# A change to a kernel

A Trainium2 kernel in raw Bass. Each change is traced through the code before it is run; then its result is given, and at the end why.

## The inputs

The reference program's inputs, by name, type and shape:

~~~text
x: float32 [8, 64, 256]
ctx_1024: float32 [8, 1024, 256]
mask_BxSxS2_ik1: int32 [8, 64, 1024]
L0_xattn_w_q: float32 [256, 256]
L0_xattn_w_k: float32 [256, 256]
L0_xattn_w_v: float32 [256, 256]
L0_xattn_w_o: float32 [256, 256]
L0_xattn_b_q: float32 [256]
L0_xattn_b_k: float32 [256]
L0_xattn_b_v: float32 [256]
L0_xattn_b_o: float32 [256]
L0_attn_log_dt: float32 [256, 1]
L0_attn_inv_w_real: float32 [256, 16]
L0_attn_w_imaginary: float32 [256, 16]
L0_attn_B: float32 [256, 16, 2]
L0_attn_P: float32 [1, 256, 16, 2]
L0_attn_C: float32 [256, 16, 2]
L0_attn_D: float32 [256]
L0_ffn_keys: float32 [16, 256]
L0_ffn_w1: float32 [16, 1024, 256]
L0_ffn_b1: float32 [16, 1024]
L0_ffn_w2: float32 [16, 256, 1024]
L0_ffn_b2: float32 [16, 256]
L0_ffn_rw: float32 [16, 256]
L0_ffn_rb: float32 [16]
L1_xattn_gamma: float32 [256]
L1_xattn_beta: float32 [256]
L1_attn_W_in: float32 [1024, 256]
L1_attn_W_out: float32 [256, 512]
L1_attn_W_sB: float32 [16, 512]
L1_attn_W_sC: float32 [16, 512]
L1_attn_W_sD1: float32 [128, 512]
L1_attn_W_sD2: float32 [512, 128]
L1_attn_conv_w: float32 [512, 1, 4]
L1_attn_conv_b: float32 [512]
L1_attn_A_param: float32 [512, 16]
L1_attn_D_param: float32 [512]
L1_ffn_gate_w: float32 [8, 256]
L1_ffn_wg: float32 [8, 128, 256]
L1_ffn_wu: float32 [8, 128, 256]
L1_ffn_wd: float32 [8, 256, 128]
L1_ffn_sg: float32 [128, 256]
L1_ffn_su: float32 [128, 256]
L1_ffn_sd: float32 [256, 128]
~~~

## The kernel

This version passes the check below. Parts that the changes do not touch are left out, as marked.

~~~python
from contextlib import ExitStack
import concourse.bass as bass
import numpy as np
from concourse import mybir
F32 = mybir.dt.float32
F32R = mybir.dt.float32r
I32 = mybir.dt.int32
ACT = mybir.ActivationFunctionType
ALU = mybir.AluOpType
AX = mybir.AxisListType
P = 128
B, S, D = 8, 64, 256
KEYS = 1024
TOK = B * S
TC = TOK // P
DC = D // P
KC = KEYS // P
HEADS, DH = 16, 16
HPC = HEADS // DC
PAIRS, PAIR_W = HPC // 2, 2 * DH
EPS = 1e-5
NSTATE, MODES = 16, 5
E0, TOP0, F0 = 16, 4, 1024
FC = F0 // P
E1, TOP1 = 9, 2
ROUTED1 = E1 - 1
DI, DISCR, KER = 512, 128, 4
CC = DI // P
NEG = -9000000000000000.0
EW = 2 * DC * F0
UNITS = FC
# ... lines 32 to 38 stand in the diff
GROUPS = NSTATE // GS
FB = 3
LAYERS = 6
Q_BANKS, FIRST_BANKS = (2, 3, 5, 6), (4, 7)
KEYS_AT, VALUES_AT, NEXT_KEYS_AT = (0, 2), (1, 3, 5, 7), (4, 6)
EARLY = 2
UNITS1 = CC * GROUPS
HELD_BANKS, Y_BANK, GATE_BANK, B_BANKS, C_BANK = (0, 2), 2, 3, (6, 3), 7
EARLY_IN = 1
X1_BANKS = (4, 5)
UP_BANKS, DOWN_BANKS, TURN_BANK = (0, 1, 7), (4, 5), 6
EARLY_BANKS, ROUTE_BANKS = (7, 6, 7, 7), (7, 6, 7, 6)
LOGIT_BANKS, SQUARE_BANK = (2, 4, 5, 0), 1
STACKS = D // 64
STAGE_AT, PHASE_AT, PLAN_END = 51 * 1024, 83 * 1024, 207 * 1024
def columns(widths):
    at, out = 0, {}
    for name, width in widths:
        out[name] = (at, at + width)
        at += width
    return out, at
FIRST, FIRST_W = columns([("wq", DC * 2 * D), ("bq", STACKS), ("wk", DC * D), ("bk", DC), ("wv", DC * D)])
TABLE, TABLE_W = columns([
    ("ident", P), ("quad", 4), ("pick", PAIR_W), ("before0", E0 * E0),
    ("before1", ROUTED1 * ROUTED1), ("ar", MODES), ("ai", MODES), ("cr", MODES), ("ci", MODES),
    ("alpha", B * MODES), ("beta", B * MODES), ("ones", P), ("minus_half", TC), ("minus_one", DC * MODES)])
LATER, LATER_W = columns([
    ("wo", DC * D), ("log_dt", DC), ("inv_w", DC * NSTATE), ("w_im", DC * NSTATE), ("B", DC * NSTATE * 2),
    ("P", DC * NSTATE * 2), ("C", DC * NSTATE * 2), ("D", DC), ("keys", DC * E0), ("rw", DC * E0),
    ("b1", E0 * FC), ("w_in", DC * 2 * DI), ("w_sbc", CC * 2 * NSTATE), ("w_sd1", CC * DISCR), ("w_sd2", DI),
    ("conv_w", CC * KER), ("conv_b", CC), ("a_param", CC * NSTATE), ("d_param", CC), ("w_out", CC * D),
    ("gate_w", DC * ROUTED1)])
ROWS, ROWS_W = columns([("bv", D), ("bo", D), ("gamma", D), ("beta", D), ("rb", E0)])
def part(tile, layout, name):
    a, b = layout[name]
    return tile[:, a:b]
class Order:
    def __init__(self, eng, sem):
        self.eng, self.sem, self.count = eng, sem, 0
    def mark(self, ins):
        self.count += 1
        ins.then_inc(self.sem, 1)
    def settle(self):
        self.eng.wait_ge(self.sem, self.count)
    def step(self, ins):
        self.mark(ins)
        self.settle()
def over(ap, n, axis):
    ap = ap.unsqueeze(axis)
    shape = list(ap.shape)
    shape[axis] = n
    return ap.broadcast_to(shape)
def build(nc, d, out):
    ctx = ExitStack()
    with ctx:
        names = set()
        def sem(name):
            assert name not in names
            names.add(name)
            return ctx.enter_context(nc.semaphore(name))
        base = -(-nc.sbuf_base // 64) * 64
        place = {"common": base, "stage": base + STAGE_AT, "phase": base + PHASE_AT}
# ... lines 101 to 162 left out
        y_tile = [sb("phase", f"y_tile{k}", [P, D]) for k in range(YB)]
# ... lines 164 to 182 left out
        hot_meta = sb("phase", "hot_meta", [P, HOT, 1 + E0])
        over_gate = sb("phase", "over_gate", [P, OVER])
        spare = sb("phase", "spare", [P, TILES])
        token_f = sb("phase", "token_f", [P, TILES])
        token = sb("phase", "token", [P, TILES], I32)
# ... lines 188 to 190 left out
        x_rows = sb("phase", "x_rows", [P, TILES - HOT, XW])
        hot = [sb("phase", f"hot{i}", [P, TC, P]) for i in range(HOT)]
# ... lines 193 to 201 left out
        zero = sb("common", "zero", [P, TILES * XW // Z_PARTS])
# ... lines 203 to 218 left out
        x_slots = nc.dram_tensor("x_slots", (TILES * P, XW), F32, kind="Internal").ap()
# ... lines 220 to 231 left out
        probsT2.append(sb("phase", "probsT21", [P, KC, P]))
        place["phase"] = top
        place["stage"] = base + STAGE_AT
        Bbc = sb("phase", "Bbc", [P, NSTATE, TOK])
        Cbc = sb("phase", "Cbc", [P, NSTATE, TOK])
        a_pad = sb("phase", "a_pad", [P, CC, B, S + KER - 1])
        aT = sb("phase", "aT", [P, CC, TOK])
        gT = sb("phase", "gT", [P, CC, TOK])
        delta = sb("phase", "delta", [P, CC, TOK])
        drive = sb("phase", "drive", [P, CC, TOK])
        conv_acc = sb("phase", "conv_acc", [P, CC, TOK])
        gated_sum = sb("phase", "gated_sum", [P, TOK])
        bc = sb("stage", "bc", [4 * NSTATE, TOK], F32R)
        two_hot = sb("stage", "two_hot", [4 * NSTATE, 2 * NSTATE], F32R)
        lowT = sb("stage", "lowT", [P, TOK])
        acc = lowT
        inject = [sb("stage", f"inject{k}", [P, GS, TOK]) for k in range(2)]
        shown = [sb("stage", f"shown{k}", [P, GS, TOK]) for k in range(2)]
        wf = [sb("phase", f"wf{k}", [P, 3 * D]) for k in range(FB)]
        place["phase"] = top
        f_hi = [sb("phase", f"f_hi{k}", [P, 3 * D], F32R) for k in range(FB)]
        f_lo = [sb("phase", f"f_lo{k}", [P, 3 * D], F32R) for k in range(FB)]
        x1_hi = sb("phase", "x1_hi", [P, DC, TOK], F32R)
        x1_lo = sb("phase", "x1_lo", [P, DC, TOK], F32R)
        act_f = [sb("phase", f"act_f{k}", [P, TOK]) for k in range(FB)]
        hid_f = [sb("phase", f"hid_f{k}", [P, TOK]) for k in range(FB)]
        hid_hi = [sb("phase", f"hid_hi{k}", [P, TOK], F32R) for k in range(FB)]
        hid_lo = [sb("phase", f"hid_lo{k}", [P, TOK], F32R) for k in range(FB)]
        logits1 = sb("phase", "logits1", [P, TC, ROUTED1])
        above1 = sb("phase", "above1", [P, TC, ROUTED1, ROUTED1])
        tied1 = sb("phase", "tied1", [P, TC, ROUTED1, ROUTED1])
        rank1 = sb("phase", "rank1", [P, TC, ROUTED1])
        best1 = sb("phase", "best1", [P, TC])
        gate1 = sb("phase", "gate1", [P, TC, E1])
        banks = ctx.enter_context(nc.psum_tensor("banks", [P, 8, 512], F32))
        def pb(i):
            return banks[:, i, :] if isinstance(i, int) else banks[:, bass.ds(i, 1), :].rearrange("p a n -> p (a n)")
        def two(i):
            return banks[:, 2 * i:2 * i + 2, :].rearrange("p a n -> p (a n)")
        loaded = {n: sem("loaded_" + n) for n in ("x", "first", "table", "later", "rows", "b2")}
        ctx_loaded = sem("ctx_loaded")
        raw_loaded = [sem(f"raw_loaded{k}") for k in range(WB)]
        stored = sem("stored")
        dve_step, pool_step = sem("dve_step"), sem("pool_step")
        stats_ready, moments_ready, var_ready, rstd_ready, xn_ready = (
            sem(n) for n in ("stats_ready", "moments_ready", "var_ready", "rstd_ready", "xn_ready"))
        pair_var_ready, pair_rstd_ready = sem("pair_var_ready"), sem("pair_rstd_ready")
        xt_done, xt0_ready, xt1_ready = sem("xt_done"), sem("xt0_ready"), sem("xt1_ready")
        q_done, q_hi_ready, q_lo_ready, heads_ready = sem("q_done"), sem("q_hi_ready"), sem("q_lo_ready"), sem("heads_ready")
        w_hi_ready, w_lo_ready, ctx_hi_ready, ctx_lo_ready = (
            sem(n) for n in ("w_hi_ready", "w_lo_ready", "ctx_hi_ready", "ctx_lo_ready"))
        proj_done, k_hi_ready, piece_taken = sem("proj_done"), sem("k_hi_ready"), sem("piece_taken")
        scores_done, raw_max, max_ready, exp_done = sem("scores_done"), sem("raw_max"), sem("max_ready"), sem("exp_done")
        t_done, pt0_ready, pt1_ready = sem("t_done"), sem("pt0_ready"), sem("pt1_ready")
        quarter_done, masked_ready, attn_ready = sem("quarter_done"), sem("masked_ready"), sem("attn_ready")
        inverted, diag_ready, spread_taken, tile_added = (
            sem(n) for n in ("inverted", "diag_ready", "spread_taken", "tile_added"))
        out_done, x_updated = sem("out_done"), sem("x_updated")
        s4_norm = sem("s4_norm")
        s4_exp, taps_ready = sem("s4_exp"), sem("taps_ready")
        conv_ready, silu_ready, back_done = sem("conv_ready"), sem("silu_ready"), sem("back_done")
        zeroed, sel_ready, counted, slots_ready, scattered = (
            sem(n) for n in ("zeroed", "sel_ready", "counted", "slots_ready", "scattered"))
        rows_turned, xT_ready, y_taken = (sem(n) for n in ("rows_turned", "xT_ready", "y_taken"))
        rows_loaded = [sem(f"rows_loaded{k}") for k in range(len(X_PIECES) - 1)]
        y_added = sem("y_added")
        gathered = [sem(f"gathered{t}") for t in range(TC)]
        keys_ready, logits_done, ssq_ready = sem("keys_ready"), sem("logits_done"), sem("ssq_ready")
        centred, gate_exp, gate_ready = sem("centred"), sem("gate_exp"), sem("gate_ready")
        gate_turned, gateT_ready, bias_done = (sem(n) for n in ("gate_turned", "gateT_ready", "bias_done"))
        up_done, gelu_done, down_done = sem("up_done"), sem("gelu_done"), sem("down_done")
        mask_loaded = sem("mask_loaded")
        ctxT2_loaded, ctxN2_loaded, wf_loaded = raw_loaded[1:], rows_loaded + [zeroed], [loaded[n] for n in ("x", "first", "table")]
        maskneg_ready, scores2_done, max2_ready, exp2_done = (
            sem(n) for n in ("maskneg_ready", "scores2_done", "max2_ready", "exp2_done"))
        turned2, left2_ready, right2_ready, mixed_done = (sem(n) for n in ("turned2", "left2_ready", "right2_ready", "mixed_done"))
        mixed_taken = sem("mixed_taken")
        early_turned, early_ready = sem("early_turned"), sem("early_ready")
        expa_ready, pads_ready, ag_done, a_ready, g_ready = (sem(n) for n in ("expa_ready", "pads_ready", "ag_done", "a_ready", "g_ready"))
        conv1_ready, a_silu, bc_done, bc_ready = (sem(n) for n in ("conv1_ready", "a_silu", "bc_done", "bc_ready"))
        low_done, low_ready, step_done, abs_ready, soft_ready, drive_ready = (
            sem(n) for n in ("low_done", "low_ready", "step_done", "abs_ready", "soft_ready", "drive_ready"))
        soft_taken, relu_ready, cut_ready = (sem(n) for n in ("soft_taken", "relu_ready", "cut_ready"))
        Bbc_done, Cbc_done = (sem(n) for n in ("Bbc_done", "Cbc_done"))
        Bbc_ready = [sem(f"Bbc{s}_ready") for s in range(GS)]
        Cbc_ready = [sem(f"Cbc{s}_ready") for s in range(GS)]
        decay_ready, inject_ready, scanned, shown_ready, shown_used, y_ready, gated_ready = (
            sem(n) for n in ("decay_ready", "inject_ready", "scanned", "shown_ready", "shown_used", "y_ready", "gated_ready"))
        gates_done = sem("gates_done")
        bc_hi_ready, two_hot_ready, first_tap, exp_soft, projected = (
            sem(n) for n in ("bc_hi_ready", "two_hot_ready", "first_tap", "exp_soft", "projected"))
        out1_done = sem("out1_done")
        logits1_done, centred1, gate1_exp, gate1_ready = (sem(n) for n in ("logits1_done", "centred1", "gate1_exp", "gate1_ready"))
        f_hi_ready, f_lo_ready, x1_hi_ready, x1_lo_ready, gu_done, gu_free, silu1_ready, hid_ready = (
            sem(n) for n in ("f_hi_ready", "f_lo_ready", "x1_hi_ready", "x1_lo_ready", "gu_done", "gu_free", "silu1_ready", "hid_ready"))
        hid_hi_ready, hid_lo_ready, down1_done, combined1 = (
            sem(n) for n in ("hid_hi_ready", "hid_lo_ready", "down1_done", "combined1"))
        def starts(m):
            return delta[:, m, :].rearrange("p (b s) -> p b s", b=B)[:, :, 0:1]
        def raw_loads(k):
            return 16 * len(range(k, TILES, WB))
        def norm_of(k, t):
            return TC * (k - 1) + t + 1
        def piece_at(b, step, last=False):
            return 8 * b + (3 + step - sum(last and step > at for at in NEXT_KEYS_AT))
        block = ctx.enter_context(nc.Block())
        @block.sync
        def _(sp):
            sp.dma_start(X[:], d["x"].rearrange("(c p) n -> p c n", p=P)).then_inc(loaded["x"], 16)
            sp.dma_start(table[:], d["table"]).then_inc(loaded["table"], 16)
            sp.dma_start(first[:], d["first"]).then_inc(loaded["first"], 16)
            sp.dma_start(ctx_raw[:], d["ctxT"][0]).then_inc(ctx_loaded, 16)
            sp.dma_start(rows[:], d["rows"]).then_inc(loaded["rows"], 16)
            sp.dma_start(later[:], d["later"]).then_inc(loaded["later"], 16)
            sp.dma_start(b2[:], d["b2"]).then_inc(loaded["b2"], 16)
            with sp.Fori(0, B - 1) as n:
                sp.wait_ge(ctx_lo_ready, DC * n + DC)
                sp.dma_start(ctx_raw[:], d["ctxT"][bass.ds(n + 1, 1)].rearrange("a p c n -> p (a c) n")).then_inc(ctx_loaded, 16)
            def expert(i):
                if i < E0:
                    of = d["w0"][i]
                else:
                    if i == E0:
                        sp.wait_ge(slots_ready, 2)
                    e = sp.value_load(owner[0:1, i - E0:i - E0 + 1], min_val=0, max_val=E0 - 1)
                    of = d["w0"][bass.ds(e, 1)].rearrange("a p n -> p (a n)")
                sp.dma_start(raw[i % WB][:], of).then_inc(raw_loaded[i % WB], 16)
            def context_T(p):
                sp.dma_start(ctxT2[p][:], d["ctxT"][2 * p:2 * p + 2].rearrange("b p c n -> p b c n"))\
                    .then_inc(ctxT2_loaded[p], 16)
            def context_N(p):
# ... lines 363 to 380 left out
            sp.wait_ge(down_done, UNITS)
# ... lines 382 to 384 left out
            for k, (a, b) in enumerate(zip(X_PIECES, X_PIECES[1:])):
                if k == 1:
                    sp.dma_start(hot_meta[:], by_row[:, 0:HOT, D:XW]).then_inc(rows_loaded[1], 16)
                sp.dma_start(x_rows[:, a - HOT:b - HOT, :], by_row[:, a:b, :]).then_inc(rows_loaded[k], 16)
            for i in range(TILES):
                sp.wait_ge(down_done, UNITS * (i + 1))
                if i and i + WB < TILES:
                    expert(i + WB)
                if i >= TILES - WB and i < TILES - 1:
                    p, normal = divmod(i - (TILES - WB), 2)
                    (context_N if normal else context_T)(p)
            sp.wait_ge(y_added, 16 * TILES)
# ... lines 397 to 415 left out
        def _(pool):
# ... lines 417 to 558 left out
                        tt(s4l[k][:, :, c, :], over(Z[k][:, :, c], B, 1),
                           part(table, TABLE, name).rearrange("p (l m) -> p l m", l=B), mul)
                tt(s4l[0][:], s4l[0][:], s4l[1][:], add)
                for m in range(1, MODES):
                    tt(s4l[0][:, :, :, 0], s4l[0][:, :, :, 0], s4l[0][:, :, :, m], add)
                order.step(nc.gpsimd.tensor_copy(taps[:], s4l[0][:, :, :, 0]))
                nc.gpsimd.tensor_tensor(taps[:, 0, :], taps[:, 0, :], part(later, LATER, "D"), add).then_inc(taps_ready, 1)
            pool.wait_ge(loaded["table"], 16)
            for t in range(TC):
                rstd_of(1, t)
            for j, n in enumerate(("wk", "wv")):
                pool.wait_ge(w_hi_ready, j + 1)
                nc.gpsimd.tensor_tensor(w_kv[j][1][:], part(first, FIRST, n).rearrange("p (c n) -> p c n", c=DC),
                                        w_kv[j][0][:].bitcast(F32), ALU.subtract).then_inc(w_lo_ready, 1)
            context_low(0, 0)
            split_heads(0)
            taps_parts = filter_taps()
            next(taps_parts)
            context_low(1, 1)
            diagonals(0, 0)
            split_heads(1)
            next(taps_parts)
            for b in range(1, B - 1):
                diagonals(b - 1, 1)
                next(taps_parts)
                context_low(b + 1, (b + 1) % 2)
                diagonals(b, 0)
                split_heads(b + 1)
            diagonals(B - 2, 1)
            next(taps_parts)
            for _ in taps_parts:
                pass
            for t in range(TC - 1):
                rstd_of(2, t)
            diagonals(B - 1, 0)
            diagonals(B - 1, 1)
            rstd_of(2, TC - 1)
            pool.wait_ge(x_updated, 1)
            nc.gpsimd.memset(zero[:], 0.0).then_inc(pads_ready, 1)
            keys3 = part(later, LATER, "keys").rearrange("p (c e) -> p c e", c=DC)
            rw3 = part(later, LATER, "rw").rearrange("p (c e) -> p c e", c=DC)
            order.step(nc.gpsimd.tensor_tensor(key_sum[:], keys3, keys3, ALU.add))
            nc.gpsimd.tensor_tensor(key_sum[:], key_sum[:], rw3, ALU.add).then_inc(keys_ready, 1)
            order.step(nc.gpsimd.tensor_tensor(key_sq[:], keys3, keys3, ALU.mult))
            nc.gpsimd.tensor_scalar(key_sq[:], key_sq[:], -1.0, 0.0, ALU.mult, ALU.add).then_inc(keys_ready, 1)
            for t in range(TC):
                rstd_of(3, t)
            pool.wait_ge(zeroed, 32)
            pool.wait_ge(slots_ready, 1)
            pool.wait_ge(gate_ready, 1)
            for t in range(TC):
                for j in range(TOP0):
                    k = TOP0 * t + j
                    nc.gpsimd.indirect_dma_start(x_slots, bass.IndirectOffsetOnAxis(slots[:, k:k + 1], 0), x_ext[:, t, :], None)\
                        .then_inc(scattered, 16)
            def mask_term(p):
                pool.wait_ge(mask_loaded, 16 * TC)
                nc.gpsimd.tensor_scalar(mask[p][:].bitcast(F32), mask[p][:], 0, NEG * 16, ALU.is_equal, ALU.mult)\
                    .then_inc(maskneg_ready, 1)
            def rstd_of_pair(p):
                pool.wait_ge(pair_var_ready, p + 1)
                nc.gpsimd.tensor_tensor(stat2[:, p, 3:4], stat2[:, p, 2:3], part(table, TABLE, "minus_half")[:, 0:1], ALU.pow)\
                    .then_inc(pair_rstd_ready, 1)
            def add_rows(i):
                pool.wait_ge(y_taken, i + 1)
                if i:
                    pool.wait_ge(y_added, 16 * i)
                nc.gpsimd.indirect_dma_start(x_added, bass.IndirectOffsetOnAxis(token[:, i:i + 1], 0), y_tile[i % YB][:], None,
                                             compute_op=ALU.add).then_inc(y_added, 16)
            for i in range(TILES):
                add_rows(i)
                if i < TC:
                    mask_term(i)
            for t in range(TC):
                rstd_of(4, t)
            for p in range(TC):
                rstd_of_pair(p)
                rstd_of(5, p)
            pool.wait_ge(x_updated, 4)
            nc.gpsimd.memset(a_pad[:, :, :, 0:KER - 1], 0.0).then_inc(pads_ready, 1)
            def injected(m):
                for g in range(GROUPS):
                    n = GROUPS * m + g
                    if m == 0:
                        for ready in Bbc_ready:
                            pool.wait_ge(ready, g + 1)
                    if g == 0:
                        pool.wait_ge(drive_ready, m + 1)
                    if n >= 2:
                        pool.wait_ge(scanned, n - 1)
                    nc.gpsimd.tensor_tensor(inject[g % 2][:], Bbc[:, GS * g:GS * (g + 1), :],
                                            over(drive[:, m, :], GS, 1), ALU.mult).then_inc(inject_ready, 1)
                    if g == GROUPS // 2 and m + 1 < CC:
                        step_end(m + 1)
            def step_end(m):
                pool.wait_ge(soft_ready, CC)
                pool.wait_ge(relu_ready, CC)
                nc.gpsimd.tensor_tensor(delta[:, m, :], delta[:, m, :], drive[:, m, :], ALU.add).then_inc(soft_taken, 1)
                pool.wait_ge(soft_taken, m + 1)
                nc.gpsimd.tensor_tensor(drive[:, m, :], delta[:, m, :], aT[:, m, :], ALU.mult).then_inc(drive_ready, 1)
                pool.wait_ge(drive_ready, m + 1)
                nc.gpsimd.memset(starts(m), 0.0).then_inc(cut_ready, 1)
            pool.wait_ge(a_silu, CC)
            for m in range(CC):
                injected(m)
            def split_low1(n):
                for k in range(FB):
                    pool.wait_ge(f_hi_ready, FB * n + (k + 1))
                    nc.gpsimd.tensor_tensor(f_lo[k][:], wf[k][:], f_hi[k][:].bitcast(F32), ALU.subtract).then_inc(f_lo_ready, 1)
            for t in range(TC):
                rstd_of(6, t)
            split_low1(0)
            with pool.Fori(1, E1 // FB) as n:
                split_low1(n)
        @block.scalar
        def _(act):
            def transposed(k):
                act.wait_ge(xt_done, 2 * k - 1)
                nc.scalar.activation(xnT[:, 0, :], pb(0), ACT.Copy).then_inc(xt0_ready, 1)
            def token_high(k, in_banks, to, ready, low_ready):
                for c in range(DC):
                    act.wait_ge(xt_done, 2 * k - 5 + c)
                    nc.scalar.activation(to[:, c, :], pb(in_banks[c]), ACT.Copy).then_inc(ready, 1)
                act.wait_ge(low_ready, 1)
                nc.scalar.activation(xnT[:, 0, :], pb(in_banks[0]), ACT.Copy).then_inc(xt0_ready, 1)
            def context_high(b, k):
                act.wait_ge(ctx_loaded, 16 * b + 16)
                for c in range(DC):
                    nc.scalar.activation(ctx_hi[k][:, c, :], ctx_raw[:, c, :], ACT.Copy).then_inc(ctx_hi_ready, 1)
# ... lines 688 to 751 left out
            for i in range(TILES):
                if i < E0:
                    at = UNITS * i
                else:
                    if i == E0:
                        act.wait_ge(slots_ready, 2)
                    at = act.value_load(owner[0:1, i - E0:i - E0 + 1], min_val=0, max_val=E0 - 1) * UNITS
                for u in range(UNITS):
                    n = UNITS * i + u
# ... lines 761 to 895 left out
        def _(dve):
# ... lines 897 to 1036 left out
            order.mark(nc.vector.tensor_scalar(by_tile[:], inc[:, 0:E0], float(P), None, ALU.mult))
            order.mark(nc.vector.tensor_scalar(first_row[:], inc[:, 0:E0], float(P), -float(P), ALU.mult, ALU.add))
            order.mark(nc.vector.tensor_scalar(over_row[:], inc[:, 0:E0], -float(P), float(P * E0), ALU.mult, ALU.add))
            order.mark(nc.vector.memset(earlier[:, 0:1], 0.0))
# ... lines 1041 to 1044 left out
            order.mark(nc.vector.tensor_scalar(x_ext[:, :, D], x_ext[:, :, D], here[:], None, ALU.add))
            order.mark(nc.vector.memset(picked[:], 0.0))
            order.mark(nc.vector.memset(restart[:], 1.0))
            order.step(nc.vector.memset(afresh[:], 1.0))
            order.mark(nc.vector.memset(restart[:, :, 0:1], 0.0))
            order.mark(nc.vector.memset(afresh[:, :, 0:1], 0.0))
# ... lines 1051 to 1053 left out
            for c in range(DC):
                order.step(nc.vector.tensor_scalar(conv[0][:, c, :], xnT[:, c, :], taps[:, 0, c:c + 1], None, ALU.mult))
                for l in range(1, B):
                    later_cols = conv[0][:, c, l * S:TOK]
                    ins = nc.vector.scalar_tensor_tensor(later_cols, xnT[:, c, 0:TOK - l * S], taps[:, l, c:c + 1],
# ... lines 1059 to 1084 left out
            def router():
                dve.wait_ge(logits_done, 1)
                order.step(nc.vector.tensor_tensor(rb[:], pb(SQUARE_BANK)[:, 0:E0], part(rows, ROWS, "rb"), ALU.add))
                for t in range(TC):
# ... lines 1089 to 1092 left out
                    order.mark(nc.vector.max(largest[:, t, :], logits[:, t, :]))
                order.settle()
                least = over(largest[:, :, TOP0 - 1], E0, 2)
                order.mark(nc.vector.tensor_tensor(above[:], logits[:], least, ALU.is_gt))
                order.step(nc.vector.tensor_tensor(tied[:], logits[:], least, ALU.is_equal))
                order.mark(nc.vector.tensor_reduce(more[:], above[:], AX.X, ALU.add))
# ... lines 1099 to 1102 left out
                order.mark(nc.vector.tensor_tensor(sel[:], above[:], tied[:], ALU.add))
                dve.wait_ge(sel_ready, 1)
                nc.vector.tensor_tensor_scan(flat(passed[:]), flat(afresh[:]), flat(picked[:]), 0.0, ALU.mult, ALU.add)                    .then_inc(sel_ready, 1)
                order.settle()
            def centre():
                nc.vector.tensor_tensor(logits[:], logits[:], over(largest[:, :, 0], E0, 2), ALU.subtract).then_inc(centred, 1)
            def count_within():
                order.step(nc.vector.tensor_tensor_scan(flat(nth[:]), flat(restart[:]), flat(sel[:]), 0.0, ALU.mult, ALU.add))
                order.step(nc.vector.tensor_tensor(nth[:], nth[:], sel[:], ALU.mult))
                order.mark(nc.vector.tensor_tensor(chosen[:], over(nth[:], TOP0, 2),
                                                   over(over(inc[:, 0:TOP0], TC, 1), E0, 3), ALU.is_equal))
            def one_hot(i):
                nc.vector.tensor_tensor(hot[i][:], over(pos[:, :, i], P, 2), over(inc[:], TC, 1), ALU.is_equal).then_inc(sel_ready, 1)
            def place_rows():
                dve.wait_ge(counted, 1)
                found = pb(3)[:, 0:E0 * (TC + 1)].rearrange("p (e t) -> p t e", t=TC + 1)
                before, total = found[:, 0:TC, :], found[:, TC, :]
                order.step(nc.vector.scalar_tensor_tensor(pos[:], before, 1.0, sel[:], ALU.add, ALU.mult))
                one_hot(0)
                gates()
                order.mark(nc.vector.tensor_tensor(slot[:], before, over(first_row[:], TC, 1), ALU.add))
                order.step(nc.vector.tensor_tensor(past[:], over(total, TOP0 - 1, 2), over(by_tile[:, 0:TOP0 - 1], E0, 1), ALU.is_gt))
                order.step(nc.vector.tensor_reduce(extra[:], past[:], AX.X, ALU.add))
                order.step(nc.vector.tensor_tensor_scan(extra_sum[:], unit[:, 0:E0], extra[:], 0.0, ALU.mult, ALU.add))
                order.step(nc.vector.tensor_tensor(shift[:], extra_sum[:], extra[:], ALU.subtract))
                order.step(nc.vector.scalar_tensor_tensor(shift[:], shift[:], float(P), over_row[:], ALU.mult, ALU.add))
                order.step(nc.vector.scalar_tensor_tensor(shifted[:], before, float(P), over(shift[:], TC, 1), ALU.is_ge, ALU.mult))
                order.step(nc.vector.tensor_tensor(slot[:], slot[:], shifted[:], ALU.add))
                order.step(nc.vector.tensor_tensor(chosen[:], chosen[:], over(slot[:], TOP0, 2), ALU.mult))
                order.step(nc.vector.tensor_reduce(slot_f[:], chosen[:], AX.X, ALU.add))
                nc.vector.tensor_copy(slots[:], slot_f[:].rearrange("p t j -> p (t j)")).then_inc(slots_ready, 1)
            def owners():
                order.step(nc.vector.tensor_tensor(ended[:], over(extra_sum[:], OVER, 1), over(inc[:, 0:OVER], E0, 2), ALU.is_lt))
                order.step(nc.vector.tensor_reduce(owner_f[:], ended[:], AX.X, ALU.add))
                order.step(nc.vector.tensor_scalar(owner_f[:], owner_f[:], float(E0 - 1), None, ALU.min))
                nc.vector.tensor_copy(owner[:], owner_f[0:1, :]).then_inc(slots_ready, 1)
                order.step(nc.vector.tensor_scalar(over_gate[:], owner_f[:], 1.0, None, ALU.add))
                order.step(nc.vector.tensor_tensor(owner_hot[:], over(over_gate[:], E0, 2), over(inc[:, 0:E0], OVER, 1), ALU.is_equal))
            def gates():
                dve.wait_ge(gate_exp, 1)
                order.step(nc.vector.tensor_tensor(gate[:], gate[:], sel[:], ALU.mult))
                order.step(nc.vector.tensor_reduce(best[:], gate[:], AX.X, ALU.add))
                order.step(nc.vector.reciprocal(best[:], best[:]))
                nc.vector.tensor_tensor(x_ext[:, :, D + 1:XW], gate[:], over(best[:], E0, 2), ALU.mult).then_inc(gate_ready, 1)
            def tokens_of(tiles, found):
                order.step(nc.vector.tensor_scalar(spare[:, tiles], found, 0.0, here[:], ALU.is_equal, ALU.mult))
                order.step(nc.vector.scalar_tensor_tensor(token_f[:, tiles], found, float(TOK), spare[:, tiles], ALU.add, ALU.add))
                order.step(nc.vector.tensor_copy(token[:, tiles], token_f[:, tiles]))
            def rows_arrive(k):
                if k == 1:
                    dve.wait_ge(rows_loaded[1], 32)
                    tokens_of(slice(0, HOT), hot_meta[:, :, 0])
                else:
                    dve.wait_ge(rows_loaded[k], 16)
                a, b = X_PIECES[k], X_PIECES[k + 1]
                tokens_of(slice(a, b), x_rows[:, a - HOT:b - HOT, D])
                if k == 2:
                    order.step(nc.vector.tensor_tensor(owner_hot[:], owner_hot[:], x_rows[:, E0 - HOT:TILES - HOT, D + 1:XW], ALU.mult))
                    order.step(nc.vector.tensor_reduce(over_gate[:], owner_hot[:], AX.X, ALU.add))
            def gate_at(i):
                if i < HOT:
                    return hot_meta[:, i, 1 + i:2 + i]
                if i < E0:
                    return x_rows[:, i - HOT, D + 1 + i:D + 2 + i]
                return over_gate[:, i - E0:i - E0 + 1]
            def take_rows(i):
                dve.wait_ge(rows_turned, i + 1)
                if i >= 2:
                    dve.wait_ge(up_done, UNITS * (i - 1))
                nc.vector.tensor_copy(xT[i % 2][:].rearrange("p c n -> p (c n)"), pb(TURN_BANK)[:, 0:DC * P]).then_inc(xT_ready, 1)
            def take_tile(i):
                dve.wait_ge(down_done, UNITS * (i + 1))
                if i >= YB:
                    dve.wait_ge(y_added, 16 * (i - YB + 1))
                y, o = y_tile[i % YB][:], pb(DOWN_BANKS[i % 2])[:, 0:D]
                if i < HOT - 1:
                    order.mark(nc.vector.tensor_copy(y, o))
                else:
                    nc.vector.tensor_scalar(y, o, gate_at(i), None, ALU.mult).then_inc(y_taken, 1)
            def weigh_tile(i):
                order.settle()
                nc.vector.tensor_scalar(y_tile[i][:], y_tile[i][:], gate_at(i), None, ALU.mult).then_inc(y_taken, 1)
            dve.wait_ge(x_updated, 2)
            layer_norm(3)
            router()
            count_within()
            centre()
            order.settle()
            place_rows()
            take_rows(0)
            for i in range(1, HOT):
                one_hot(i)
            owners()
            for i in range(TILES):
                if i + 1 < TILES:
                    take_rows(i + 1)
                if i == HOT - 1:
                    for k in range(len(X_PIECES) - 1):
                        rows_arrive(k)
                    for j in range(HOT - 1):
                        weigh_tile(j)
                if i == 3:
                    dve.wait_ge(bias_done, 1)
                    order.step(nc.vector.tensor_tensor(
                        X[:], X[:], banks[:, 2:4, :].rearrange("p a (t n) -> p (a t) n", n=D), ALU.add))
                take_tile(i)
            def arrive(t):
                dve.wait_ge(gathered[t], 16)
                order.step(nc.vector.tensor_tensor(X[:, t, :], X[:, t, :], x_sum[:, t, :], ALU.add))
                norm_begin(4, t)
            def greatest(p):
                k = p % 2
                dve.wait_ge(scores2_done, p + 1)
                dve.wait_ge(maskneg_ready, p + 1)
                if p >= 2:
                    dve.wait_ge(turned2, 2 * (p - 1))
                order.step(nc.vector.tensor_tensor(probs2[k][:], two(k), mask[p][:].bitcast(F32), ALU.add))
                order.step(nc.vector.tensor_reduce(stat2[:, p, 0:1], probs2[k][:], AX.X, ALU.max))
                nc.vector.tensor_scalar(stat2[:, p, 0:1], stat2[:, p, 0:1], -1.0 / 16, None, ALU.mult).then_inc(max2_ready, 1)
            def normalise(p):
                dve.wait_ge(exp2_done, p + 1)
                order.step(nc.vector.tensor_scalar(stat2[:, p, 1:2], stat2[:, p, 1:2], stat2[:, p, 1:2], EPS, ALU.mult, ALU.mult))
                raw, scaled = pb(6 + p % 2)[:, 0:D], xn[:, p, :]
                dve.wait_ge(mixed_done, p + 1)
                order.step(nc.vector.bn_stats(stats[:, p, :], raw))
                order.step(nc.vector.bn_aggr(moments[:, p, :], stats[:, p, :]))
                nc.vector.tensor_tensor(stat2[:, p, 2:3], moments[:, p, 1:2], stat2[:, p, 1:2], ALU.add).then_inc(pair_var_ready, 1)
                nc.vector.scalar_tensor_tensor(scaled, raw, moments[:, p, 0:1], part(rows, ROWS, "gamma"),
                                               ALU.subtract, ALU.mult).then_inc(mixed_taken, 1)
                dve.wait_ge(mixed_taken, p + 1)
                dve.wait_ge(pair_rstd_ready, p + 1)
                order.mark(nc.vector.scalar_tensor_tensor(X[:, p, :], scaled, stat2[:, p, 3:4], X[:, p, :], ALU.mult, ALU.add))
            def leave(p):
                order.settle()
                if p == TC - 1:
                    dve.sem_inc(x_updated, 1)
                norm_begin(5, p)
                norm_tile(5, p)
            arrive(0)
            for t in range(TC):
                if t + 1 < TC:
                    arrive(t + 1)
                norm_tile(4, t)
            dve.wait_ge(xn_ready, norm_of(4, TC - 1))
            order.mark(nc.vector.tensor_tensor(X[:], X[:], over(part(rows, ROWS, "beta"), TC, 1), ALU.add))
            dve.sem_inc(x_updated, 1)
# ... lines 1249 to 1258 left out
            for m in range(CC):
# ... lines 1260 to 1262 left out
                for k in range(KER - 1):
                    ins = nc.vector.scalar_tensor_tensor(y, a_pad[:, m, :, k:k + S], conv_w[:, m, k:k + 1], y, ALU.mult, ALU.add)
# ... lines 1265 to 1400 left out
        def _(pe):
# ... lines 1402 to 1548 left out
                pe.wait_ge(sel_ready, i + 3)
                if i:
                    pe.wait_ge(xT_ready, i)
                for c in range(DC):
                    for t in range(TC):
                        last = mm(pb(TURN_BANK)[:, c * P:(c + 1) * P], x_ext[:, t, c * P:(c + 1) * P], hot[i][:, t, :], t == 0, t == TC - 1)
                last.then_inc(rows_turned, 1)
            def turn_rows(i):
                if i < HOT:
                    return dispatch(i)
                if i in X_PIECES:
                    pe.wait_ge(rows_loaded[X_PIECES.index(i)], 32 if i == X_PIECES[1] else 16)
                if i:
                    pe.wait_ge(xT_ready, i)
                for c in range(DC):
                    last = nc.tensor.transpose(pb(TURN_BANK)[:, c * P:(c + 1) * P], x_rows[:, i - HOT, c * P:(c + 1) * P], ident)
                last.then_inc(rows_turned, 1)
            def up(n):
                i, u = divmod(n, UNITS)
                if u == 0:
                    pe.wait_ge(raw_loaded[i % WB], 16 * (i // WB + 1))
                    pe.wait_ge(xT_ready, i + 1)
                if n >= 3:
                    pe.wait_ge(gelu_done, n - 2)
                for c in range(DC):
                    at = c * F0 + u * P
                    last = mm(pb(UP_BANKS[n % 3])[:, 0:P], raw[i % WB][:, at:at + P], xT[i % 2][:, c, :], c == 0, c == DC - 1)
                last.then_inc(up_done, 1)
            def down(n):
                i, u = divmod(n, UNITS)
                pe.wait_ge(gelu_done, n + 1)
                if u == 0 and i >= 2:
                    pe.wait_ge(y_taken, i - 1)
                at = EW // 2 + u * D
                mm(pb(DOWN_BANKS[i % 2])[:, 0:D], mid[n % HB][:], raw[i % WB][:, at:at + D], u == 0, u == UNITS - 1).then_inc(down_done, 1)
            def count_rows():
                pe.wait_ge(sel_ready, 1)
                mm(pb(3)[:, 0:E0 * (TC + 1)], earlier[:, 0:P], picked[:, :, 1:TC + 2], True, False)
                pe.wait_ge(sel_ready, 2)
                mm(pb(3)[:, 0:E0 * (TC + 1)], ones, passed[:, :, 0:TC + 1], False, True).then_inc(counted, 1)
            def square_keys():
                pe.wait_ge(x_updated, 2)
                pe.wait_ge(keys_ready, 2)
                for c in range(DC):
                    last = mm(pb(SQUARE_BANK)[:, 0:E0], ones, key_sq[:, c, :], c == 0, c == DC - 1)
                last.then_inc(logits_done, 1)
            def route(t):
                pe.wait_ge(early_ready, t + 1)
                for c in range(DC):
                    last = mm(pb(LOGIT_BANKS[t])[:, 0:E0], xnT[:, c, t * P:(t + 1) * P], key_sum[:, c, :], c == 0, c == DC - 1)
                last.then_inc(logits_done, 1)
            square_keys()
            turn_tokens(3, 0, ROUTE_BANKS)
            turn_tokens(3, 1, ROUTE_BANKS)
            for t in range(TC):
                route(t)
                if t + 2 < TC:
                    turn_tokens(3, t + 2, ROUTE_BANKS)
            count_rows()
            turn_rows(0)
            up(0)
# ... lines 1610 to 1616 stand in the diff
                down(n)
                if i == 2 and u == 5:
                    pe.wait_ge(gate_ready, 1)
                    for t in range(TC):
                        last = nc.tensor.transpose(pb(3)[0:E0, t * P:(t + 1) * P], x_ext[:, t, D + 1:XW], ident)
                    last.then_inc(gate_turned, 1)
                if i == 3 and u == 2:
                    pe.wait_ge(gateT_ready, 1)
                    pe.wait_ge(loaded["b2"], 16)
                    for t in range(TC):
                        last = mm(pb(2 + t // 2)[:, (t % 2) * D:(t % 2 + 1) * D], gateT[:, t, :], b2[:], True, True)
                    last.then_inc(bias_done, 1)
            def score2(p):
                k = p % 2
                pe.wait_ge(ctxT2_loaded[p], raw_loads(p + 1) + 16)
                if p >= 2:
                    pe.wait_ge(max2_ready, p - 1)
                pe.wait_ge(early_ready, TC + p + 1)
                for half in range(2):
                    for c in range(DC):
                        for b in range(2):
                            last = mm(pb(2 * k + half)[64 * b:64 * b + 64, :], xnT[:, c, p * P + S * b:p * P + S * (b + 1)],
                                      ctxT2[p][:, b, c, half * 512:(half + 1) * 512], c == 0, c == DC - 1)
                last.then_inc(scores2_done, 1)
            def turn2(p):
                pe.wait_ge(exp2_done, p + 1)
                for half in range(2):
                    if p:
                        pe.wait_ge(right2_ready if half else left2_ready, p)
                    for j in range(KC // 2):
                        kc = half * (KC // 2) + j
                        last = nc.tensor.transpose(pb(4 + half)[:, j * P:(j + 1) * P], probs2[p % 2][:, kc * P:(kc + 1) * P], ident)
                    last.then_inc(turned2, 1)
            def mix2(p):
                pe.wait_ge(ctxN2_loaded[p], 48 if p % 2 else 32)
                pe.wait_ge(left2_ready, p + 1)
                pe.wait_ge(right2_ready, p + 1)
                if p >= 2:
                    pe.wait_ge(mixed_taken, p - 1)
                for kc in range(KC):
                    for b in range(2):
                        last = mm(pb(6 + p % 2)[64 * b:64 * b + 64, 0:D], probsT2[p % 2][:, kc, S * b:S * (b + 1)], ctxN2[p][:, b, kc, :],
                                  kc == 0, kc == KC - 1)
                last.then_inc(mixed_done, 1)
            turn_tokens(4, 0, EARLY_BANKS)
            score2(0)
            turn_tokens(4, 1, EARLY_BANKS)
            score2(1)
            turn2(0)
            for p in range(TC):
                if p + 2 < TC:
                    turn_tokens(4, p + 2, EARLY_BANKS)
                    score2(p + 2)
                if p + 1 < TC:
                    turn2(p + 1)
                mix2(p)
            w_in = weights(later, LATER, "w_in", DC)
            def project_in(o, m, cols=slice(0, TOK)):
                for c in range(DC):
                    last = mm(o[:, cols], w_in[:, c, m * P:(m + 1) * P], xnT[:, c, cols], c == 0, c == DC - 1)
                return last
# ... lines 1678 to 1897 left out
~~~

## The check

Each version is built for the chip and then run in the instruction-level simulator with its race detector on. The run must end, and the outputs must be finite and agree with the reference within bounds. A version can fail by a data race, a semaphore race, a deadlock, NaN or inf, wrong values, a read of memory that it has not written, or a refusal by the build. The simulator fills memory that was never written with NaN and refuses most reads of bytes that still belong to an earlier tile. The race detector takes semaphore waits and drains, with what follows from them, as order. Queue order serves between TensorE's matmuls and transposes, except in the row-tile case below; on another engine it does not order a compute instruction's write after an earlier compute instruction's read, whatever the distance. It also counts as data races, when nothing orders them, two engines on one PSUM bank and 32-partition quadrant, reads included; two matmuls from different row tiles of one tiling mode into one bank and quadrant; and two Pool instructions in which different Q7 cores both read or both write the same 16 partitions, the cores being counted from each operand's start partition. A wait on an engine's compute instruction covers its earlier compute instructions. Most reads of SBUF or PSUM bytes last written under another tensor's name are refused, padding included.

## Change 1, to the kernel above

~~~diff
--- before.py
+++ after.py
@@ -32,7 +32,7 @@
 OVER = E0 - 1
 TILES = E0 + OVER
 WB, HB, YB = 5, 4, 4
-HOT = 3
+HOT = 4
 X_PIECES = (HOT, HOT + 4, E0, TILES)
 XW, Z_PARTS = D + 1 + E0, 13
 GS = 2
@@ -1610,7 +1610,7 @@
             up(1)
             for n in range(TILES * UNITS):
                 i, u = divmod(n, UNITS)
-                if u == 0 and i + 1 < TILES:
+                if u == UNITS // 2 and i + 1 < TILES:
                     turn_rows(i + 1)
                 if n + 2 < TILES * UNITS:
                     up(n + 2)
~~~

### Trace

1. Hunk 1 sets `HOT` from 3 to 4. It touches `X_PIECES`, the `hot` list, `hot_meta`, `x_rows`, `dispatch`, `one_hot`, `rows_arrive`, `take_tile`, `weigh_tile`, and with them `sel_ready`, `rows_loaded`, `dve_step` and `y_taken`. Hunk 2 issues `turn_rows(i + 1)` at unit 4 of tile i instead of unit 0, since `UNITS` is `FC`, 1024 // 128 = 8. It touches `rows_turned`, `xT_ready` and bank 6 (`TURN_BANK`).

2. Constants: `OVER` is 15 and `TILES` is 31. `X_PIECES` becomes (4, 8, 16, 31), still three pieces. `x_rows` has 27 slots, and `i - HOT` runs 0 to 26 for tiles 4 to 30. `hot_meta` holds four tiles, and the `gate_at` index `1 + i` reaches 4 of 17 columns. These indices fit.

3. SBUF per partition: one more `hot` tile costs 512 * 4 = 2048 bytes and one more `hot_meta` row 68, while `x_rows` gives back 273 * 4 = 1092. Growth is 1024 bytes in the phase region. The total rests on left-out lines and cannot be formed.

4. Does `dispatch(3)` get its `pe.wait_ge(sel_ready, i + 3)`, value 6? `count_rows` waits for values 1 and 2, the scan gives one of those, and `one_hot(0)` to `one_hot(3)` bring the count to 6. DVE runs `for i in range(1, HOT)` before its tile loop, so the wait can be met.

5. Is the later turn still early enough for `up`? `up(8)` is issued at n = 6, and needs `xT_ready` 2. `turn_rows(1)` is issued at n = 4. DVE at i = 0 runs `take_rows(1)`, which needs `rows_turned` 2, then `take_tile(0)`, which needs `down_done` 8. PE reaches n = 7 without a wait on `y_taken`. Tile 0 closes.

6. Tile 1: `turn_rows(2)` is issued at n = 12. DVE at i = 1 runs `take_rows(2)`, needing `rows_turned` 3 and `up_done` 8, then `take_tile(1)`, needing `down_done` 16. `up(16)` at n = 14 needs `xT_ready` 3, which `take_rows(2)` supplies. Tile 1 closes too.

7. Who raises `y_taken` for tile 2? At n = 16, PE issues `up(18)`, then `down(16)` with u = 0 and i = 2: `pe.wait_ge(y_taken, i - 1)`, value 1. In `take_tile`, `if i < HOT - 1` now covers tiles 0, 1 and 2, and those run `order.mark(nc.vector.tensor_copy(y, o))`, which raises only `dve_step`. The first printed increment is in `weigh_tile(0)`, under `if i == HOT - 1`, now i = 3.

8. DVE at i = 2 must first pass `take_rows(3)`, which waits `rows_turned` 4. `turn_rows(3)` sits at n = 20 on PE, behind the blocked `down(16)`. Had that been issued earlier, `take_tile(2)` would wait `down_done` 24, which also needs `down(16)`. So i = 3 and `weigh_tile(0)` are never reached.

9. Does hunk 2 close a cycle by itself? With `HOT` at 3, weighing would come at i = 2, yet after `take_rows(3)`, whose turn at n = 20 follows `down(16)`. `y_taken` would still be 0 there. Each hunk alone therefore suffices to stop PE at n = 16.

10. Could another engine break the cycle? Pool's `add_rows(0)` waits `y_taken` 1 itself. SP's loop for tile 2 waits `down_done` 24. ScalarE's lines are partly left out, but the printed uses give `y_taken` to DVE alone. As the Trainium skill's big-picture page says, engines run their own streams and meet only through semaphores, so nothing lets PE past an unmet wait.

11. Is anything worse met earlier? For tiles 0 and 1, `turn_rows` still waits `xT_ready` before rewriting bank 6, and `take_rows(2)` waits `up_done` 8 before reusing `xT[0]`. No race appears there. The forecast is a hang at `down(16)`: PE waits for `y_taken`, DVE for `rows_turned` 4, on every schedule. The unformed space total is only a possibility and ranks below it.

Verdict before the run: it deadlocks (chance of passing: 2 in 100).

### Result

The version deadlocked.

~~~text
DeadlockException: Deadlock detected!
simulate(): machine quiescent with 40 timeline(s) still parked — deadlock:
  Core 0: PE waits for DVE, DVE waits for PE.
  The program has branches, so an instruction said to be still to come may never run.
  Core 0: PE is stuck at I-7117 (Matmult, kernel.py:1403): y_taken (Sem165) is 0 and must be >= 1. DVE I-4648 (TensorScalarPtr, kernel.py:1184) would add 1, but comes 22 instructions after I
~~~

## Trying a fix

Steps 7 and 8 found this: PE I-7117 is `down(16)`, with `y_taken` 0 against 1, and DVE I-4648 is the late `weigh_tile(0)`. The repair must report each early copy to PE, while Pool still waits for weighing; counting both on `y_taken` needs no new semaphore.

~~~diff
--- before.py
+++ after.py
@@ -621,5 +621,5 @@
                     .then_inc(pair_rstd_ready, 1)
             def add_rows(i):
-                pool.wait_ge(y_taken, i + 1)
+                pool.wait_ge(y_taken, HOT + i)
                 if i:
                     pool.wait_ge(y_added, 16 * i)
@@ -1177,9 +1177,8 @@
                 y, o = y_tile[i % YB][:], pb(DOWN_BANKS[i % 2])[:, 0:D]
                 if i < HOT - 1:
-                    order.mark(nc.vector.tensor_copy(y, o))
+                    nc.vector.tensor_copy(y, o).then_inc(y_taken, 1)
                 else:
                     nc.vector.tensor_scalar(y, o, gate_at(i), None, ALU.mult).then_inc(y_taken, 1)
             def weigh_tile(i):
-                order.settle()
                 nc.vector.tensor_scalar(y_tile[i][:], y_tile[i][:], gate_at(i), None, ALU.mult).then_inc(y_taken, 1)
             dve.wait_ge(x_updated, 2)
@@ -1200,4 +1199,5 @@
                     for k in range(len(X_PIECES) - 1):
                         rows_arrive(k)
+                    dve.wait_ge(y_taken, HOT - 1)
                     for j in range(HOT - 1):
                         weigh_tile(j)
@@ -1579,5 +1579,5 @@
                 pe.wait_ge(gelu_done, n + 1)
                 if u == 0 and i >= 2:
-                    pe.wait_ge(y_taken, i - 1)
+                    pe.wait_ge(y_taken, i - 1 if i <= HOT else i + HOT - 2)
                 at = EW // 2 + u * D
                 mm(pb(DOWN_BANKS[i % 2])[:, 0:D], mid[n % HB][:], raw[i % WB][:, at:at + D], u == 0, u == UNITS - 1).then_inc(down_done, 1)
~~~

Copies bring `y_taken` to 3, weighings to 6, and tile 3 to 7. PE waits for 1, 2, 3, then 7, each raised without needing the blocked `down`; Pool starts at 4, after `weigh_tile(0)`. The wait for 3 orders copies before weighing. Left-out uses of `y_taken` and shifted phase tensors remain risks, though the build has already accepted the space, so a pass is likely. Chance of passing: 85 in 100.

The patched version passed the check.

The pass confirms that the new counts of `y_taken` break the cycle and that the extra 1024 bytes bring no fault the check sees; the patched version was not run on a chip. The patch cures the fault and gives up neither hunk nor an overlap: each changed wait counts the one copy or weighing it needs, and the wait for `HOT - 1` replaces `order.settle()`. Neither hunk was run alone. No left-out use of `y_taken` failed.

## Why change 1 failed

The deciding rule comes from the code: two semaphore waits on two engines can never be met when each has the increment it needs behind the other. The Trainium skill's big-picture page says engines synchronise only through semaphores, so a chip would hang too (not run).

The passing kernel had `HOT` = 3 and the turn at u = 0. `turn_rows(3)` then preceded `down(16)`, and DVE weighed at i = 2 before `take_tile(2)`.

The trace in hindsight. No step needs correcting. Steps 7 and 8 decided it. Step 9 recounts correctly: either hunk alone would block PE at n = 16 (not run separately). The growth in step 3 is 2048 + 68 - 1092 = 1024 bytes for the printed buffers. The total rested on left-out lines; the failing version was built and reached the simulator, so that doubt is settled, and the patched version passed with the same buffers. Step 10 rested partly on left-out ScalarE lines; the message bears it out, with a DVE instruction as the increment still to come. The trace named no second fault, and the run of the patched version showed none.

To carry over. When a change delays an increment, such as the one that frees a PSUM bank, or moves a producer later in a queue, follow each wait that depends on it, such as that of the bank's next writer, and check that the wait does not stand ahead of what that increment needs.
